# A change to a kernel

A Trainium2 kernel in raw Bass for eight cores. Each change is traced through the code before it is run; then its result is given, and at the end why.

## The inputs

From the reference program:

~~~python
kernel_name = 'mk_seq_postln_d1_jaxref_1024_752de4'
def setup_inputs(seed: int = 0):
    np.random.seed(seed)
    _w = jnp.asarray
    def _L0_attn_setup():
        import jax, jax.numpy as jnp
        import numpy as np
        D_MODEL = 1024
        B, S = (4, 4096)
        def _linear_scan(x_scan, a):
            def combine(l, r):
                al, xl = l
                ar, xr = r
                return (al * ar, ar * xl + xr)
            _, h = jax.lax.associative_scan(combine, (a, x_scan), axis=1)
            return h
        key = jax.random.key(seed)
        ks = jax.random.split(key, 4)
        scale = 1.0 / np.sqrt(D_MODEL)
        return {'x': jax.random.normal(ks[0], (B, S, D_MODEL), dtype=jnp.float32), 'Wg': jax.random.normal(ks[1], (D_MODEL, D_MODEL), dtype=jnp.float32) * scale, 'bg': jnp.zeros((D_MODEL,), dtype=jnp.float32), 'Wv': jax.random.normal(ks[2], (D_MODEL, D_MODEL), dtype=jnp.float32) * scale, 'bv': jnp.zeros((D_MODEL,), dtype=jnp.float32), 'Wd': jax.random.normal(ks[3], (D_MODEL, D_MODEL), dtype=jnp.float32) * scale, 'bd': jnp.ones((D_MODEL,), dtype=jnp.float32)}
    _L0_attn_in = _L0_attn_setup()
    def _L0_ffn_setup():
        import jax, jax.numpy as jnp
        import numpy as np
        DIM = 1024
        def _reference_tuple_inner(x, W_r, W_k, W_v, mu_r, mu_k):
            B, T, C = x.shape
            x_prev = jnp.concatenate([jnp.zeros((B, 1, C), x.dtype), x[:, :-1, :]], axis=1)
            xr = mu_r * x + (1.0 - mu_r) * x_prev
            xk = mu_k * x + (1.0 - mu_k) * x_prev
            r = jax.nn.sigmoid(jnp.einsum('btc,dc->btd', xr, W_r))
            k = jnp.einsum('btc,dc->btd', xk, W_k)
            k_act = jnp.square(jax.nn.relu(k))
            out = r * jnp.einsum('btc,dc->btd', k_act, W_v)
            new_state = x[:, -1, :]
            return (out, new_state)
        key = jax.random.key(seed)
        ks = jax.random.split(key, 6)
        B, T, C = (8, 2048, DIM)
        x = jax.random.normal(ks[0], (B, T, C), dtype=jnp.float32)
        s = 1.0 / np.sqrt(C)
        W_r = jax.random.uniform(ks[1], (C, C), jnp.float32, -s, s)
        W_k = jax.random.uniform(ks[2], (C, C), jnp.float32, -s, s)
        W_v = jax.random.uniform(ks[3], (C, C), jnp.float32, -s, s)
        mu_r = jax.random.uniform(ks[4], (C,), jnp.float32)
        mu_k = jax.random.uniform(ks[5], (C,), jnp.float32)
        return {'x': x, 'W_r': W_r, 'W_k': W_k, 'W_v': W_v, 'mu_r': mu_r, 'mu_k': mu_k}
    _L0_ffn_in = _L0_ffn_setup()
    _d = {
        "L0_attn_x": _L0_attn_in["x"],
        "L0_attn_Wg": _L0_attn_in["Wg"],
        "L0_attn_bg": _L0_attn_in["bg"],
        "L0_attn_Wv": _L0_attn_in["Wv"],
        "L0_attn_bv": _L0_attn_in["bv"],
        "L0_attn_Wd": _L0_attn_in["Wd"],
        "L0_attn_bd": _L0_attn_in["bd"],
        "L0_ffn_W_r": _L0_ffn_in["W_r"],
        "L0_ffn_W_k": _L0_ffn_in["W_k"],
        "L0_ffn_W_v": _L0_ffn_in["W_v"],
        "L0_ffn_mu_r": _L0_ffn_in["mu_r"],
        "L0_ffn_mu_k": _L0_ffn_in["mu_k"],
    }
    _x0 = _d["L0_attn_x"]
    _d["L0_attn_x"] = jax.random.normal(jax.random.fold_in(jax.random.key(seed), 1), (8, 4096, 1024), dtype=_x0.dtype)
    del _x0
    return _d
~~~

## The kernel

This version passes the check below.

~~~python
import contextlib
import numpy as np
import concourse.bass as bass
import concourse.mybir as mybir
from concourse.bass_utils import run_bass_kernel_spmd
F32 = mybir.dt.float32
BF16 = mybir.dt.bfloat16
AF = mybir.ActivationFunctionType
ALU = mybir.AluOpType
D = 1024
NB = 8
T = 8
N = 512
SEQ = T * N
EPS = 1e-5
UNITS = [(t, k) for k in range(NB) for t in (0, 1)] + [(t, k) for t in range(2, T) for k in range(NB)]
UIDX = {tk: u for u, tk in enumerate(UNITS)}
NU = len(UNITS)
NSLOT = NU + NB * T
END = NSLOT + 7
STAT_AT = {0: 17, 1: 22, 2: 27}
STAT_AT.update({t: 8 * t + 9 for t in range(3, T)})
STAT_AT.update({T + t: NU + 8 * t + 9 for t in range(T)})
Q_STATS = {s: q for q, s in STAT_AT.items()}
Q_FIRST = {s + 1: q for q, s in STAT_AT.items()}
Q_SECOND = {s + 2: q for q, s in STAT_AT.items()}
Q_THIRD = {s + 3: q for q, s in STAT_AT.items()}
Q_FOURTH = {s + 4: q for q, s in STAT_AT.items()}
SUM_AT = {}
SQ_AT = {}
for t in range(T):
    for k in range(4):
        free = {1: 18, 2: 23}.get(t, 0)
        SUM_AT.setdefault(max(free, UIDX[(t, 4 + k)] + 1), []).append((t, k))
        SQ_AT.setdefault(max(free, UIDX[(t, 2 * k + 1)] + 2), []).append((t, k))
        SUM_AT.setdefault(NU + 8 * t + 8, []).append((T + t, k))
        SQ_AT.setdefault(NU + 8 * t + (7, 8, 9, 9)[k], []).append((T + t, k))
MIX_AT = {}
for k in range(NB):
    MIX_AT.setdefault(NU - 8 + k, []).append((0, k))
for t in range(1, T):
    for k in range(NB):
        MIX_AT.setdefault(NU + 8 * (t - 1) + min(k, 6), []).append((t, k))
ZUSE = {0: (0, 1), 1: (1, 1), 2: (2, 1), 3: (0, 2), 4: (1, 2), 5: (0, 3), 6: (1, 3), 7: (0, 4)}
def build_nc():
    nc = bass.Bass("TRN2", target_bir_lowering=False)
    xt = nc.dram_tensor("xt", [T, 128, NB * N], F32, kind="ExternalInput").ap()
    wg_d = nc.dram_tensor("wg", [128, 8192], F32, kind="ExternalInput").ap()
    wv_d = nc.dram_tensor("wv", [128, 8192], F32, kind="ExternalInput").ap()
    wd_d = nc.dram_tensor("wd", [128, 8192], F32, kind="ExternalInput").ap()
    wr_d = nc.dram_tensor("wr", [128, 8192], F32, kind="ExternalInput").ap()
    wk_d = nc.dram_tensor("wk", [128, 8192], F32, kind="ExternalInput").ap()
    wo_d = nc.dram_tensor("wvf", [128, 8192], F32, kind="ExternalInput").ap()
    bpk_d = nc.dram_tensor("bpk", [128, 40], F32, kind="ExternalInput").ap()
    yt = nc.dram_tensor("yt", [T, 128, NB * N], F32, kind="ExternalOutput").ap()
    y1d = nc.dram_tensor("y1d", [128, NB * SEQ], F32, kind="Internal").ap()
    y1d3 = y1d.rearrange("p (k n) -> p k n", k=NB)
    es = contextlib.ExitStack()
    with es:
        def sb(name, shape, dt, stack=es):
            return stack.enter_context(nc.sbuf_tensor(name, shape, dt))
        wrb = sb("wrb", [128, 8192], BF16)
        wkb = sb("wkb", [128, 8192], BF16)
        wob = sb("wob", [128, 8192], BF16)
        z0 = sb("z0", [128, NB * (N + 1)], F32)
        z1 = sb("z1", [128, NB * (N + 1)], F32)
        xbf = [sb("xbf0", [128, NB * N], BF16), sb("xbf1", [128, NB * N], BF16)]
        xra = sb("xra", [128, NB * N], BF16)
        y1a = sb("y1a", [128, NB * (N + 1)], F32)
        dif = sb("dif", [128, 2 * N], F32)
        zs = sb("zs", [128, 4 * N], BF16)
        zq = sb("zq", [128, NB * N], BF16)
        var = sb("var", [128, N], F32)
        bpk = sb("bpk_s", [128, 40], F32)
        ones = sb("ones", [128, 128], BF16)
        carry = sb("carry", [128, NB], F32)
        eps = sb("eps", [128, 1], F32)
        part_a = contextlib.ExitStack()
        wgb = sb("wgb", [128, 8192], BF16, part_a)
        wvb = sb("wvb", [128, 8192], BF16, part_a)
        wdb = sb("wdb", [128, 8192], BF16, part_a)
        xres = sb("xres", [128, 4 * N], F32, part_a)
        sg = sb("sg", [128, 3 * N], F32, part_a)
        aa = sb("aa", [128, 3 * N], F32, part_a)
        part_a.close()
        rb = [sb("r0", [128, NB * N], F32), sb("r1", [128, NB * N], F32)]
        kab = [sb("kab0", [128, NB * N], BF16), sb("kab1", [128, NB * N], BF16)]
        xrb = sb("xrb", [128, NB * N], BF16)
        rl = sb("rl", [128, 2 * N], F32)
        bank = [es.enter_context(nc.psum_tensor(f"b{i}", [128, N], F32)) for i in range(6)]
        psm = es.enter_context(nc.psum_tensor("psm", [128, N], F32))
        psq = es.enter_context(nc.psum_tensor("psq", [128, N], F32))
        def sem(name):
            return es.enter_context(nc.semaphore(name))
        s_const, s_bpk = sem("const"), sem("bpk_in")
        s_wa = [sem(f"wa{k}") for k in range(NB)]
        s_wr, s_wk, s_wo = sem("wr_in"), sem("wk_in"), sem("wo_in")
        s_xbf = [sem(f"xbf{i}_in") for i in range(3)]
        s_xres = [sem(f"xres{i}_in") for i in range(4)]
        s_st = [[sem(f"z{i}_out{h}") for h in range(2)] for i in range(3)]
        s_y1 = [sem(f"y1_{k}_in") for k in range(NB)]
        s_yo = [[sem(f"y{i}_out{h}") for h in range(2)] for i in range(2)]
        s_trio, s_grp, s_stat = sem("trio"), sem("grp"), sem("stat")
        s_sg, s_tv, s_sd = sem("sg_done"), sem("tv_done"), sem("sd_done")
        s_msq, s_rs, s_zq = sem("msq"), sem("rs"), sem("zq_done")
        s_rl, s_kab, s_r = sem("rl_done"), sem("kab_done"), sem("r_done")
        s_xs, s_scan, s_var, s_sub, s_app = sem("xs"), sem("scan"), sem("var_done"), sem("sub"), sem("app")
        s_dif, s_mix, s_om = sem("dif_done"), sem("mix"), sem("om")
        s_aff, s_car, s_z, s_zs, s_res = sem("aff"), sem("car"), sem("z_add"), sem("zs_done"), sem("res_add")
        block = es.enter_context(nc.Block())
        zx = wkb[:, :].bitcast(F32)
        y1buf = [y1a, z1]
        xk = [xbf[0], xbf[1]]
        xr = [xra, xrb]
        xin = [xbf[0], xbf[1], xra]
        def blk(t, k):
            return t[:, k * N:(k + 1) * N]
        def ring(t, i, n):
            return t[:, (i % n) * N:(i % n + 1) * N]
        def zcols(q, lo, hi):
            if q >= T:
                return rb[(q - T) % 2][:, lo * N:hi * N]
            if ZUSE[q][0] == 2:
                return zx[:, lo * N:hi * N]
            return (z0, z1)[ZUSE[q][0]][:, lo * N:hi * N]
        def z3(q, h):
            return zcols(q, 4 * h, 4 * h + 4).rearrange("p (k n) -> p k n", k=4)
        def y1now(t, k):
            return y1buf[t % 2][:, k * (N + 1) + 1:(k + 1) * (N + 1)]
        def y1prev(t, k):
            return y1buf[t % 2][:, k * (N + 1):k * (N + 1) + N]
        mean4 = bass.AP(psm, 0, [[N, 128], [0, 4], [1, N]])
        rstd4 = bass.AP(psq, 0, [[N, 128], [0, 4], [1, N]])
        def wt(w, k, kc):
            return w[:, (k * 8 + kc) * 128:(k * 8 + kc + 1) * 128]
        @block.sync
        def _(sp):
            sp.dma_start(out=bpk[:, :], in_=bpk_d).then_inc(s_bpk, 16)
            def load_res(u):
                t, k = UNITS[u]
                if u >= 4:
                    sp.wait_ge(s_z, u - 3)
                sp.dma_start(out=ring(xres, u, 4), in_=xt[t][:, k * N:(k + 1) * N]).then_inc(s_xres[u % 4], 16)
            def load_y1(t, k):
                b, n = ZUSE[t]
                sp.wait_ge(s_st[b][k // 4], 16 * n)
                if t == 0:
                    sp.wait_ge(s_const, 4)
                    sp.dma_start(out=y1now(0, k), in_=y1d3[:, k, 0:N]).then_inc(s_y1[k], 16)
                    return
                b, n = ZUSE[t - 1]
                sp.wait_ge(s_st[b][k // 4], 16 * n)
                if t == 1:
                    sp.wait_ge(s_st[1][0], 16 * ZUSE[6][1])
                    sp.wait_ge(s_st[1][1], 16 * ZUSE[6][1])
                else:
                    sp.wait_ge(s_res, 8 * (t - 2) + k + 1)
                sp.dma_start(out=y1buf[t % 2][:, k * (N + 1):(k + 1) * (N + 1)],
                             in_=y1d3[:, k, t * N - 1:(t + 1) * N]).then_inc(s_y1[k], 16)
            def store(q, h):
                sp.wait_ge(s_app, 2 * q + h + 1)
                if q < T:
                    sp.dma_start(out=y1d3[:, 4 * h:4 * h + 4, q * N:(q + 1) * N],
                                 in_=z3(q, h)).then_inc(s_st[ZUSE[q][0]][h], 16)
                else:
                    sp.dma_start(out=yt[q - T][:, 4 * h * N:(4 * h + 4) * N],
                                 in_=zcols(q, 4 * h, 4 * h + 4)).then_inc(s_yo[(q - T) % 2][h], 16)
            for u in range(3):
                load_res(u)
            for s in range(END):
                if s + 3 < NU:
                    load_res(s + 3)
                if s in Q_THIRD:
                    store(Q_THIRD[s], 0)
                if s in Q_FOURTH:
                    store(Q_FOURTH[s], 1)
                if s == 40:
                    for k in range(NB):
                        load_y1(0, k)
                if s == NU - 1:
                    for k in range(NB):
                        load_y1(1, k)
                if s >= NU and (s - NU) // 8 + 1 < T:
                    t, j = (s - NU) // 8 + 1, (s - NU) % 8
                    if t >= 2:
                        for k in ((0, 1, 2), (3, 4), (5, 6, 7))[j] if j < 3 else ():
                            load_y1(t, k)
            for i in range(2):
                for h in range(2):
                    sp.wait_ge(s_yo[i][h], 16 * (T // 2))
        @block.gpsimd
        def _(g):
            g.memset(ones[:, :], 1.0 / D).then_inc(s_const, 1)
            g.memset(carry[:, :], 0.0).then_inc(s_const, 1)
            g.memset(eps[:, :], EPS).then_inc(s_const, 1)
            g.memset(bass.AP(y1a, 0, [[NB * (N + 1), 128], [N + 1, NB]]), 0.0).then_inc(s_const, 1)
            def load_x(t, h):
                if t >= 3:
                    last = UIDX[(t - 3, NB - 1)]
                    g.wait_ge(s_trio, 3 * last + 3)
                g.dma_start(out=xin[t % 3][:, 4 * h * N:(4 * h + 4) * N],
                            in_=xt[t][:, 4 * h * N:(4 * h + 4) * N]).then_inc(s_xbf[t % 3], 16)
            def load_wa(k):
                cols = slice(k * 1024, (k + 1) * 1024)
                g.dma_start(out=wgb[:, cols], in_=wg_d[:, cols]).then_inc(s_wa[k], 16)
                g.dma_start(out=wvb[:, cols], in_=wv_d[:, cols]).then_inc(s_wa[k], 16)
                g.dma_start(out=wdb[:, cols], in_=wd_d[:, cols]).then_inc(s_wa[k], 16)
            load_x(0, 0)
            load_x(0, 1)
            load_wa(0)
            load_x(1, 0)
            load_x(1, 1)
            for k in range(1, NB):
                load_wa(k)
                if k == 4:
                    load_x(2, 0)
                    load_x(2, 1)
            def affine(u):
                g.wait_ge(s_sd, u + 1)
                g.tensor_scalar(out=ring(aa, u, 3), in0=ring(aa, u, 3), scalar1=0.998, scalar2=0.001,
                                op0=ALU.mult, op1=ALU.add).then_inc(s_aff, 1)
            def z_add(u):
                t, k = UNITS[u]
                g.wait_ge(s_scan, u + 1)
                zb = zcols(t, k, k + 1)
                g.tensor_copy(out=carry[:, k:k + 1], in_=zb[:, N - 1:N]).then_inc(s_car, 1)
                g.wait_ge(s_car, u + 1)
                g.wait_ge(s_xres[u % 4], 16 * (u // 4 + 1))
                g.tensor_tensor(out=zb, in0=zb, in1=ring(xres, u, 4), op=ALU.add).then_inc(s_z, 1)
            def pair_sum(q, k):
                if q < T:
                    g.wait_ge(s_z, UIDX[(q, 4 + k)] + 1)
                else:
                    g.wait_ge(s_res, 8 * (q - T) + 4 + k + 1)
                if q >= 1:
                    g.wait_ge(s_stat, q)
                g.tensor_tensor(out=blk(zs, k), in0=zcols(q, k, k + 1), in1=zcols(q, 4 + k, 5 + k),
                                op=ALU.add).then_inc(s_zs, 1)
            def res_add(t, k):
                g.wait_ge(s_om, 8 * t + k + 1)
                zb = blk(rb[t % 2], k)
                g.tensor_tensor(out=zb, in0=zb, in1=y1now(t, k), op=ALU.add).then_inc(s_res, 1)
            for s in range(END):
                if s < NU:
                    affine(s)
                if 1 <= s <= NU:
                    z_add(s - 1)
                if NU < s <= NSLOT:
                    t, j = (s - 1 - NU) // 8, (s - 1 - NU) % 8
                    for i in range(3 * j, 3 * j + 3):
                        if i >= 16:
                            res_add(t, i - 16)
                for q, k in SUM_AT.get(s, ()):
                    pair_sum(q, k)
                if s in (16, 17, 25, 33, 41):
                    t = {16: 3, 17: 4, 25: 5, 33: 6, 41: 7}[s]
                    load_x(t, 0)
                    load_x(t, 1)
                if s == 19:
                    for c in range(4):
                        cols = slice(c * 2048, (c + 1) * 2048)
                        g.dma_start(out=wrb[:, cols], in_=wr_d[:, cols]).then_inc(s_wr, 16)
                if s == 21:
                    for c in range(4):
                        cols = slice(c * 2048, (c + 1) * 2048)
                        g.dma_start(out=wob[:, cols], in_=wo_d[:, cols]).then_inc(s_wo, 16)
                if s == 35:
                    g.wait_ge(s_st[2][0], 16)
                    g.wait_ge(s_st[2][1], 16)
                    for c in range(4):
                        cols = slice(c * 2048, (c + 1) * 2048)
                        g.dma_start(out=wkb[:, cols], in_=wk_d[:, cols]).then_inc(s_wk, 16)
        @block.scalar
        def _(a):
            a.wait_ge(s_bpk, 16)
            a.wait_ge(s_const, 4)
            def evac(u):
                t, k = UNITS[u]
                b = 3 * (u % 2)
                if u >= 3:
                    a.wait_ge(s_scan, u - 2)
                a.wait_ge(s_trio, 3 * u + 1)
                a.activation(out=ring(sg, u, 3), in_=bank[b][:, :], func=AF.Sigmoid,
                             bias=bpk[:, k:k + 1]).then_inc(s_sg, 1)
                a.wait_ge(s_trio, 3 * u + 2)
                a.activation(out=bank[b + 1][:, :], in_=bank[b + 1][:, :], func=AF.Tanh,
                             bias=bpk[:, 8 + k:9 + k]).then_inc(s_tv, 1)
                a.wait_ge(s_trio, 3 * u + 3)
                a.activation(out=ring(aa, u, 3), in_=bank[b + 2][:, :], func=AF.Sigmoid,
                             bias=bpk[:, 16 + k:17 + k]).then_inc(s_sd, 1)
            def square(q, p):
                if q < T:
                    a.wait_ge(s_z, UIDX[(q, 2 * p + 1)] + 1)
                else:
                    a.wait_ge(s_res, 8 * (q - T) + 2 * p + 2)
                if q >= 1:
                    a.wait_ge(s_stat, q)
                a.activation(out=zq[:, 2 * p * N:(2 * p + 2) * N], in_=zcols(q, 2 * p, 2 * p + 2),
                             func=AF.Square).then_inc(s_zq, 1)
            def square_mean(q):
                a.wait_ge(s_stat, q + 1)
                a.activation(out=var[:, :], in_=psm[:, :], func=AF.Square).then_inc(s_msq, 1)
            def rstd(q):
                a.wait_ge(s_var, q + 1)
                a.activation(out=var[:, :], in_=var[:, :], func=AF.Ln, bias=eps[:, 0:1]).then_inc(s_msq, 1)
                a.wait_ge(s_msq, 2 * q + 2)
                a.activation(out=psq[:, :], in_=var[:, :], func=AF.Exp, scale=-0.5).then_inc(s_rs, 1)
            def relu(n):
                t, k = n // 8, n % 8
                gidx = 24 * t + k
                a.wait_ge(s_grp, gidx + 1)
                if n >= 2:
                    a.wait_ge(s_kab, n - 1)
                a.activation(out=ring(rl, n, 2), in_=bank[gidx % 6][:, :], func=AF.Relu).then_inc(s_rl, 1)
            def relu_square(n):
                t, k = n // 8, n % 8
                a.wait_ge(s_rl, n + 1)
                if t >= 2:
                    a.wait_ge(s_grp, 24 * (t - 2) + 24)
                a.activation(out=blk(kab[t % 2], k), in_=ring(rl, n, 2), func=AF.Square).then_inc(s_kab, 1)
            def gate(n):
                t, k = n // 8, n % 8
                gidx = 24 * t + 8 + k
                a.wait_ge(s_grp, gidx + 1)
                if t >= 2:
                    a.wait_ge(s_yo[t % 2][k // 4], 16 * (t // 2))
                a.activation(out=blk(rb[t % 2], k), in_=bank[gidx % 6][:, :], func=AF.Sigmoid).then_inc(s_r, 1)
            for s in range(END):
                if s in Q_FIRST:
                    square_mean(Q_FIRST[s])
                if s < NU:
                    evac(s)
                elif s < NSLOT:
                    t, j = (s - NU) // 8, (s - NU) % 8
                    for i in range(3 * j, 3 * j + 3):
                        if i < 8:
                            relu(8 * t + i)
                            if i >= 1:
                                relu_square(8 * t + i - 1)
                        elif i < 16:
                            if i == 8:
                                relu_square(8 * t + 7)
                            gate(8 * t + i - 8)
                for q, p in SQ_AT.get(s, ()):
                    square(q, p)
                if s in Q_FIRST:
                    rstd(Q_FIRST[s])
        @block.vector
        def _(v):
            v.wait_ge(s_bpk, 16)
            v.wait_ge(s_const, 4)
            def product(u):
                b = 3 * (u % 2)
                v.wait_ge(s_sg, u + 1)
                v.wait_ge(s_tv, u + 1)
                v.tensor_tensor(out=ring(sg, u, 3), in0=ring(sg, u, 3), in1=bank[b + 1][:, :],
                                op=ALU.mult).then_inc(s_xs, 1)
            def scan(u):
                t, k = UNITS[u]
                v.wait_ge(s_aff, u + 1)
                v.wait_ge(s_xs, u + 1)
                if t >= 1:
                    v.wait_ge(s_car, UIDX[(t - 1, k)] + 1)
                b, n = ZUSE[t]
                if n >= 2:
                    v.wait_ge(s_st[b][k // 4], 16 * (n - 1))
                v.tensor_tensor_scan(out=zcols(t, k, k + 1), data0=ring(aa, u, 3), data1=ring(sg, u, 3),
                                     initial=carry[:, k:k + 1], op0=ALU.mult, op1=ALU.add).then_inc(s_scan, 1)
            def variance(q):
                v.wait_ge(s_msq, 2 * q + 1)
                v.tensor_tensor(out=var[:, :], in0=psq[:, :], in1=var[:, :],
                                op=ALU.subtract).then_inc(s_var, 1)
            def centre(q, h):
                v.wait_ge(s_zs, 4 * q + 4)
                v.wait_ge(s_zq, 4 * q + 4)
                v.tensor_tensor(out=z3(q, h), in0=z3(q, h), in1=mean4, op=ALU.subtract).then_inc(s_sub, 1)
            def scale(q, h):
                v.wait_ge(s_rs, q + 1)
                v.wait_ge(s_sub, 2 * q + h + 1)
                v.tensor_tensor(out=z3(q, h), in0=z3(q, h), in1=rstd4, op=ALU.mult).then_inc(s_app, 1)
            def mix(t, k):
                n = 8 * t + k
                v.wait_ge(s_y1[k], 16 * (t + 1))
                v.tensor_tensor(out=ring(dif, n, 2), in0=y1now(t, k), in1=y1prev(t, k),
                                op=ALU.subtract).then_inc(s_dif, 1)
                v.wait_ge(s_dif, n + 1)
                if t < 2:
                    v.wait_ge(s_trio, 3 * UIDX[(6 + t, NB - 1)] + 3)
                else:
                    v.wait_ge(s_grp, 24 * (t - 2) + 8)
                v.scalar_tensor_tensor(out=blk(xk[t % 2], k), in0=ring(dif, n, 2), scalar=bpk[:, 32 + k:33 + k],
                                       in1=y1prev(t, k), op0=ALU.mult, op1=ALU.add).then_inc(s_mix, 1)
                if t == 1:
                    v.wait_ge(s_z, NU)
                elif t >= 2:
                    v.wait_ge(s_grp, 24 * (t - 2) + 16)
                v.scalar_tensor_tensor(out=blk(xr[t % 2], k), in0=ring(dif, n, 2), scalar=bpk[:, 24 + k:25 + k],
                                       in1=y1prev(t, k), op0=ALU.mult, op1=ALU.add).then_inc(s_mix, 1)
            def gated(t, k):
                gidx = 24 * t + 16 + k
                v.wait_ge(s_r, 8 * t + k + 1)
                v.wait_ge(s_grp, gidx + 1)
                zb = blk(rb[t % 2], k)
                v.tensor_tensor(out=zb, in0=zb, in1=bank[gidx % 6][:, :], op=ALU.mult).then_inc(s_om, 1)
            for s in range(END):
                if s in Q_FIRST:
                    variance(Q_FIRST[s])
                if s < NU:
                    product(s)
                    scan(s)
                elif s < NSLOT:
                    t, j = (s - NU) // 8, (s - NU) % 8
                    for i in range(3 * j, 3 * j + 3):
                        if i >= 16:
                            gated(t, i - 16)
                if s in Q_FIRST:
                    centre(Q_FIRST[s], 0)
                if s in Q_SECOND:
                    centre(Q_SECOND[s], 1)
                if s in Q_THIRD:
                    scale(Q_THIRD[s], 0)
                if s in Q_FOURTH:
                    scale(Q_FOURTH[s], 1)
                for t, k in MIX_AT.get(s, ()):
                    mix(t, k)
        @block.tensor
        def _(p):
            p.wait_ge(s_const, 4)
            def trio(u):
                t, k = UNITS[u]
                b = 3 * (u % 2)
                p.wait_ge(s_wa[k], 48)
                p.wait_ge(s_xbf[t % 3], 32 * (t // 3 + 1))
                for gi, (w, freed) in enumerate(((wgb, s_sg), (wvb, s_xs), (wdb, s_sd))):
                    if u >= 2:
                        p.wait_ge(freed, u - 1)
                    for kc in range(NB):
                        mm = p.matmul(out=bank[b + gi][:, :], lhsT=wt(w, k, kc), rhs=blk(xin[t % 3], kc),
                                      start=(kc == 0), stop=(kc == NB - 1))
                    mm.then_inc(s_trio, 1)
            def group(t, i):
                gidx = 24 * t + i
                kind, k = i // 8, i % 8
                old = gidx - 6
                if old < 0:
                    u = NU - 2 + gidx // 3
                    p.wait_ge((s_sg, s_xs, s_sd)[gidx % 3], u + 1)
                else:
                    p.wait_ge((s_rl, s_r, s_om)[old % 24 // 8], 8 * (old // 24) + old % 8 + 1)
                w = (wkb, wrb, wob)[kind]
                rhs = (xk[t % 2], xr[t % 2], kab[t % 2])[kind]
                if t == 0 and k == 0:
                    p.wait_ge((s_wk, s_wr, s_wo)[kind], 64)
                for kc in range(NB):
                    if kind == 0 and k == 0:
                        p.wait_ge(s_mix, 16 * t + 2 * kc + 1)
                    if kind == 1 and k == 0:
                        p.wait_ge(s_mix, 16 * t + 2 * kc + 2)
                    if kind == 2 and k == 0:
                        p.wait_ge(s_kab, 8 * t + kc + 1)
                    mm = p.matmul(out=bank[gidx % 6][:, :], lhsT=wt(w, k, kc), rhs=blk(rhs, kc),
                                  start=(kc == 0), stop=(kc == NB - 1))
                mm.then_inc(s_grp, 1)
            def stats(q):
                if q >= 1:
                    p.wait_ge(s_app, 2 * q)
                for k in range(4):
                    p.wait_ge(s_zs, 4 * q + k + 1)
                    p.matmul(out=psm[:, :], lhsT=ones[:, :], rhs=blk(zs, k), start=(k == 0), stop=(k == 3))
                for k in range(NB):
                    p.wait_ge(s_zq, 4 * q + k // 2 + 1)
                    mm = p.matmul(out=psq[:, :], lhsT=ones[:, :], rhs=blk(zq, k), start=(k == 0), stop=(k == NB - 1))
                mm.then_inc(s_stat, 1)
            for s in range(END):
                if s < NU:
                    trio(s)
                elif s < NSLOT:
                    t, j = (s - NU) // 8, (s - NU) % 8
                    for i in range(3 * j, 3 * j + 3):
                        group(t, i)
                if s in Q_STATS:
                    stats(Q_STATS[s])
    return nc
def slab_lin(w):
    return np.ascontiguousarray(
        np.asarray(w, np.float32).reshape(8, 128, 8, 128)
        .transpose(1, 2, 0, 3).reshape(128, 8192))
def kernel(L0_attn_x, L0_attn_Wg, L0_attn_bg, L0_attn_Wv, L0_attn_bv, L0_attn_Wd,
           L0_attn_bd, L0_ffn_W_r, L0_ffn_W_k, L0_ffn_W_v, L0_ffn_mu_r, L0_ffn_mu_k):
    x = np.asarray(L0_attn_x, dtype=np.float32)
    B = x.shape[0]
    packs = [np.asarray(a, np.float32).reshape(NB, 128).T
             for a in (L0_attn_bg, L0_attn_bv, L0_attn_bd, L0_ffn_mu_r, L0_ffn_mu_k)]
    bpk = np.ascontiguousarray(np.concatenate(packs, axis=1))
    shared = {
        "wg": slab_lin(L0_attn_Wg),
        "wv": slab_lin(L0_attn_Wv),
        "wd": slab_lin(L0_attn_Wd),
        "wr": slab_lin(np.asarray(L0_ffn_W_r, np.float32).T),
        "wk": slab_lin(np.asarray(L0_ffn_W_k, np.float32).T),
        "wvf": slab_lin(np.asarray(L0_ffn_W_v, np.float32).T),
        "bpk": bpk,
    }
    nc = build_nc()
    in_maps = []
    for b in range(B):
        m = dict(shared)
        m["xt"] = np.ascontiguousarray(
            x[b].reshape(T, N, NB, 128).transpose(0, 3, 2, 1)).reshape(T, 128, NB * N)
        in_maps.append(m)
    res = run_bass_kernel_spmd(nc, in_maps, core_ids=list(range(B)))
    out = np.empty((B, SEQ, D), dtype=np.float32)
    for b in range(B):
        out[b] = np.asarray(res.results[b]["yt"]).reshape(T, 128, NB, N).transpose(0, 3, 2, 1).reshape(SEQ, D)
    return out
~~~

## The check

Each version is built for the chip and then run in the instruction-level simulator with its race detector on. The run must end, and the outputs must be finite and agree with the reference within bounds. A version can fail by a data race, a semaphore race, a deadlock, NaN or inf, wrong values, a read of memory that it has not written, or a refusal by the build. The simulator fills memory that was never written with NaN and refuses most reads of bytes that still belong to an earlier tile.

## Change 1, to the kernel above

~~~diff
--- before.py
+++ after.py
@@ -17,10 +17,12 @@
 UIDX = {tk: u for u, tk in enumerate(UNITS)}
 NU = len(UNITS)
 NSLOT = NU + NB * T
-END = NSLOT + 7
+END = NSLOT
+LAST = T - 1
+H = N // 2
 STAT_AT = {0: 17, 1: 22, 2: 27}
 STAT_AT.update({t: 8 * t + 9 for t in range(3, T)})
-STAT_AT.update({T + t: NU + 8 * t + 9 for t in range(T)})
+STAT_AT.update({T + t: NU + 8 * t + 9 for t in range(T - 1)})
 Q_STATS = {s: q for q, s in STAT_AT.items()}
 Q_FIRST = {s + 1: q for q, s in STAT_AT.items()}
 Q_SECOND = {s + 2: q for q, s in STAT_AT.items()}
@@ -33,8 +35,9 @@
         free = {1: 18, 2: 23}.get(t, 0)
         SUM_AT.setdefault(max(free, UIDX[(t, 4 + k)] + 1), []).append((t, k))
         SQ_AT.setdefault(max(free, UIDX[(t, 2 * k + 1)] + 2), []).append((t, k))
-        SUM_AT.setdefault(NU + 8 * t + 8, []).append((T + t, k))
-        SQ_AT.setdefault(NU + 8 * t + (7, 8, 9, 9)[k], []).append((T + t, k))
+        if t < LAST:
+            SUM_AT.setdefault(NU + 8 * t + 8, []).append((T + t, k))
+            SQ_AT.setdefault(NU + 8 * t + (7, 8, 9, 9)[k], []).append((T + t, k))
 MIX_AT = {}
 for k in range(NB):
     MIX_AT.setdefault(NU - 8 + k, []).append((0, k))
@@ -107,6 +110,9 @@
         s_xs, s_scan, s_var, s_sub, s_app = sem("xs"), sem("scan"), sem("var_done"), sem("sub"), sem("app")
         s_dif, s_mix, s_om = sem("dif_done"), sem("mix"), sem("om")
         s_aff, s_car, s_z, s_zs, s_res = sem("aff"), sem("car"), sem("z_add"), sem("zs_done"), sem("res_add")
+        s_rend, s_zsv, s_end_st, s_end_sq = sem("res_end"), sem("zs_end"), sem("end_stat"), sem("end_msq")
+        s_end_var, s_end_ln, s_end_rs = sem("end_var"), sem("end_ln"), sem("end_rs")
+        s_end_sub, s_end_app, s_end_out = sem("end_sub"), sem("end_app"), sem("end_out")
         block = es.enter_context(nc.Block())
         zx = wkb[:, :].bitcast(F32)
         y1buf = [y1a, z1]
@@ -127,8 +133,21 @@
             return zcols(q, 4 * h, 4 * h + 4).rearrange("p (k n) -> p k n", k=4)
         def y1now(t, k):
             return y1buf[t % 2][:, k * (N + 1) + 1:(k + 1) * (N + 1)]
+        def half1(k, h):
+            first = k * (N + 1) + 1 + h * H
+            return y1buf[LAST % 2][:, first:first + H]
         def y1prev(t, k):
             return y1buf[t % 2][:, k * (N + 1):k * (N + 1) + N]
+        rend = rb[LAST % 2]
+        endv = var
+        def cols(h):
+            return slice(h * H, (h + 1) * H)
+        def half(t, k, h):
+            return t[:, k * N + h * H:k * N + (h + 1) * H]
+        def halves(t, k, n, h):
+            return t[:, k * N:(k + n) * N].rearrange("p (k n) -> p k n", k=n)[:, :, h * H:(h + 1) * H]
+        def over4(t, h):
+            return bass.AP(t, h * H, [[N, 128], [0, 4], [1, H]])
         mean4 = bass.AP(psm, 0, [[N, 128], [0, 4], [1, N]])
         rstd4 = bass.AP(psq, 0, [[N, 128], [0, 4], [1, N]])
         def wt(w, k, kc):
@@ -185,9 +204,16 @@
                     if t >= 2:
                         for k in ((0, 1, 2), (3, 4), (5, 6, 7))[j] if j < 3 else ():
                             load_y1(t, k)
+            yl = yt[LAST].rearrange("p (k n) -> p k n", k=NB)
+            for h in range(2):
+                for j in range(2):
+                    sp.wait_ge(s_end_app, 2 * h + j + 1)
+                    sp.dma_start(out=yl[:, 4 * j:4 * j + 4, cols(h)],
+                                 in_=halves(rend, 4 * j, 4, h)).then_inc(s_end_out, 16)
             for i in range(2):
                 for h in range(2):
-                    sp.wait_ge(s_yo[i][h], 16 * (T // 2))
+                    sp.wait_ge(s_yo[i][h], 16 * (T // 2 - i))
+            sp.wait_ge(s_end_out, 64)
         @block.gpsimd
         def _(g):
             g.memset(ones[:, :], 1.0 / D).then_inc(s_const, 1)
@@ -248,7 +274,7 @@
                 if NU < s <= NSLOT:
                     t, j = (s - 1 - NU) // 8, (s - 1 - NU) % 8
                     for i in range(3 * j, 3 * j + 3):
-                        if i >= 16:
+                        if i >= 16 and t < LAST:
                             res_add(t, i - 16)
                 for q, k in SUM_AT.get(s, ()):
                     pair_sum(q, k)
@@ -270,6 +296,22 @@
                     for c in range(4):
                         cols = slice(c * 2048, (c + 1) * 2048)
                         g.dma_start(out=wkb[:, cols], in_=wk_d[:, cols]).then_inc(s_wk, 16)
+            def res_half(j):
+                h, k = j // 8, j % 8
+                g.wait_ge(s_om, 8 * LAST + j + 1)
+                zb = half(rend, k, h)
+                g.tensor_tensor(out=zb, in0=zb, in1=half1(k, h), op=ALU.add).then_inc(s_res, 1)
+            def pair_half(h, k):
+                g.wait_ge(s_res, 8 * LAST + 8 * h + 4 + k + 1)
+                if k == 0 and h == 0:
+                    g.wait_ge(s_stat, 2 * T - 1)
+                g.tensor_tensor(out=half(zs, k, h), in0=half(rend, k, h), in1=half(rend, 4 + k, h),
+                                op=ALU.add).then_inc(s_zs, 1)
+            for h in range(2):
+                for k in range(NB - h):
+                    res_half(8 * h + k)
+                    if k >= 4 and (h == 0 or k < 6):
+                        pair_half(h, k - 4)
         @block.scalar
         def _(a):
             a.wait_ge(s_bpk, 16)
@@ -345,6 +387,28 @@
                     square(q, p)
                 if s in Q_FIRST:
                     rstd(Q_FIRST[s])
+            def square_half(h, k, n, added, count):
+                a.wait_ge(added, count)
+                if h == 0 and k == 0:
+                    a.wait_ge(s_stat, 2 * T - 1)
+                a.activation(out=halves(zq, k, n, h), in_=halves(rend, k, n, h), func=AF.Square).then_inc(s_zq, 1)
+            def statistics(h):
+                a.wait_ge(s_end_st, h + 1)
+                a.activation(out=endv[:, cols(h)], in_=psm[:, cols(h)], func=AF.Square).then_inc(s_end_sq, 1)
+                a.wait_ge(s_end_var, h + 1)
+                a.activation(out=endv[:, cols(h)], in_=endv[:, cols(h)], func=AF.Ln,
+                             bias=eps[:, 0:1]).then_inc(s_end_ln, 1)
+                a.wait_ge(s_end_ln, h + 1)
+                a.activation(out=psq[:, cols(h)], in_=endv[:, cols(h)], func=AF.Exp,
+                             scale=-0.5).then_inc(s_end_rs, 1)
+            for k in range(0, NB, 2):
+                square_half(0, k, 2, s_res, 8 * LAST + k + 2)
+            statistics(0)
+            for k in range(0, 6, 2):
+                square_half(1, k, 2, s_res, 8 * LAST + 8 + k + 2)
+            square_half(1, 6, 1, s_res, 8 * LAST + 8 + 7)
+            square_half(1, 7, 1, s_rend, 1)
+            statistics(1)
         @block.vector
         def _(v):
             v.wait_ge(s_bpk, 16)
@@ -411,7 +475,7 @@
                 elif s < NSLOT:
                     t, j = (s - NU) // 8, (s - NU) % 8
                     for i in range(3 * j, 3 * j + 3):
-                        if i >= 16:
+                        if i >= 16 and t < LAST:
                             gated(t, i - 16)
                 if s in Q_FIRST:
                     centre(Q_FIRST[s], 0)
@@ -423,6 +487,51 @@
                     scale(Q_FOURTH[s], 1)
                 for t, k in MIX_AT.get(s, ()):
                     mix(t, k)
+            def gated_half(j):
+                h, k = j // 8, j % 8
+                v.wait_ge(s_r, 8 * LAST + k + 1)
+                v.wait_ge(s_grp, 24 * LAST + 16 + j + 1)
+                zb = half(rend, k, h)
+                v.tensor_tensor(out=zb, in0=zb, in1=bank[(24 * LAST + 16 + j) % 6][:, 0:H],
+                                op=ALU.mult).then_inc(s_om, 1)
+            def variance_half(h):
+                v.wait_ge(s_end_sq, h + 1)
+                v.tensor_tensor(out=endv[:, cols(h)], in0=psq[:, cols(h)], in1=endv[:, cols(h)],
+                                op=ALU.subtract).then_inc(s_end_var, 1)
+            def centre_half(h, j):
+                zb = halves(rend, 4 * j, 4, h)
+                v.tensor_tensor(out=zb, in0=zb, in1=over4(psm, h), op=ALU.subtract).then_inc(s_end_sub, 1)
+            def scale_half(h, j):
+                v.wait_ge(s_end_rs, h + 1)
+                v.wait_ge(s_end_sub, 2 * h + j + 1)
+                zb = halves(rend, 4 * j, 4, h)
+                v.tensor_tensor(out=zb, in0=zb, in1=over4(psq, h), op=ALU.mult).then_inc(s_end_app, 1)
+            for j in range(11):
+                gated_half(j)
+            variance_half(0)
+            gated_half(11)
+            centre_half(0, 0)
+            gated_half(12)
+            centre_half(0, 1)
+            gated_half(13)
+            scale_half(0, 0)
+            gated_half(14)
+            gated_half(15)
+            v.wait_ge(s_om, 8 * LAST + 16)
+            v.tensor_tensor(out=half(rend, 7, 1), in0=half(rend, 7, 1), in1=half1(7, 1),
+                            op=ALU.add).then_inc(s_rend, 1)
+            v.wait_ge(s_res, 8 * LAST + 15)
+            v.tensor_tensor(out=half(zs, 2, 1), in0=half(rend, 2, 1), in1=half(rend, 6, 1),
+                            op=ALU.add).then_inc(s_zsv, 1)
+            v.wait_ge(s_rend, 1)
+            v.tensor_tensor(out=half(zs, 3, 1), in0=half(rend, 3, 1), in1=half(rend, 7, 1),
+                            op=ALU.add).then_inc(s_zsv, 1)
+            scale_half(0, 1)
+            variance_half(1)
+            centre_half(1, 0)
+            centre_half(1, 1)
+            scale_half(1, 0)
+            scale_half(1, 1)
         @block.tensor
         def _(p):
             p.wait_ge(s_const, 4)
@@ -477,9 +586,44 @@
                 elif s < NSLOT:
                     t, j = (s - NU) // 8, (s - NU) % 8
                     for i in range(3 * j, 3 * j + 3):
-                        group(t, i)
+                        if i < 16 or t < LAST:
+                            group(t, i)
                 if s in Q_STATS:
                     stats(Q_STATS[s])
+            def out_half(j):
+                h, k = j // 8, j % 8
+                gidx = 24 * LAST + 16 + j
+                if j < 6:
+                    p.wait_ge(s_r, 8 * LAST + j + 3)
+                else:
+                    p.wait_ge(s_om, 8 * LAST + j - 5)
+                for kc in range(NB):
+                    if j == 0:
+                        p.wait_ge(s_kab, 8 * LAST + kc + 1)
+                    mm = p.matmul(out=bank[gidx % 6][:, 0:H], lhsT=wt(wob, k, kc), rhs=half(kab[LAST % 2], kc, h),
+                                  start=(kc == 0), stop=(kc == NB - 1))
+                mm.then_inc(s_grp, 1)
+            def stat_half(h):
+                if h == 0:
+                    p.wait_ge(s_app, 2 * (2 * T - 1))
+                for k in range(4):
+                    if h == 1 and k >= 2:
+                        p.wait_ge(s_zsv, k - 1)
+                    else:
+                        p.wait_ge(s_zs, 4 * (2 * T - 1) + 4 * h + k + 1)
+                    p.matmul(out=psm[:, cols(h)], lhsT=ones[:, :], rhs=half(zs, k, h), start=(k == 0), stop=(k == 3))
+                for k in range(NB):
+                    first = 4 * (2 * T - 1) + 4 * h
+                    p.wait_ge(s_zq, first + (k // 2 + 1 if (h == 0 or k < 6) else k - 2))
+                    mm = p.matmul(out=psq[:, cols(h)], lhsT=ones[:, :], rhs=half(zq, k, h),
+                                  start=(k == 0), stop=(k == NB - 1))
+                mm.then_inc(s_end_st, 1)
+            for j in range(11):
+                out_half(j)
+            stat_half(0)
+            for j in range(11, 16):
+                out_half(j)
+            stat_half(1)
     return nc
 def slab_lin(w):
     return np.ascontiguousarray(
~~~

### Trace

1. Hunks in order.
- Constants: `END` drops from 135 to 128; `STAT_AT`, `SUM_AT` and `SQ_AT` lose q=15; `H`=256, `LAST`=7.
- Ten new semaphores (`s_rend`, `s_zsv`, `s_end_*`).
- Helpers `half1`, `half`, `halves`, `over4`, `cols`; `rend`=`rb[1]`, `endv`=`var`.
- Sync: four tail stores from `rend` to `yt[7]`; final `s_yo` waits changed; `s_end_out` 64.
- GpSimd: `res_add` skipped for t=7; `res_half` and `pair_half` added.
- Scalar: `square_half` and `statistics` on `zq`, `var`, `psm`, `psq`.
- Vector: `gated` skipped for t=7; half versions of gate, variance, centre, scale; three adds.
- Tensor: groups 16..23 of t=7 replaced by `out_half` (banks gidx%6) and `stat_half` (`psm`, `psq`).

2. Shorter loop. q=14 has `STAT_AT` 64+48+9=121, so its later stages fall on 122..125, all below 128. `SUM_AT` 120 and `SQ_AT` up to 121 fit. GpSimd's s=128 trip held only t=7 work, which is now skipped. The last `res_add` of t=6 is at s=120. No needed trip is lost.

3. Counts at loop end: `s_stat` 15, `s_app` 30, `s_zs` 60, `s_zq` 60, `s_om` 56, `s_res` 56, `s_r` 64, `s_kab` 64, `s_grp` 24·7+16=184. `s_yo[0][h]` gets tiles 0, 2, 4, 6, which is 64; `s_yo[1][h]` gets 1, 3, 5, which is 48. These match `16 * (T // 2 - i)`. Four tail stores give 64.

4. The name `cols` in the GpSimd body is assigned locally as a slice, and the new GpSimd functions call only `half` and `half1`. The other engines see the outer function. The name resolves in each.

5. Bank reuse in `out_half`. j=0 has gidx 184 and bank 4, last written by gidx 178 (gate k=2, n=58); the wait is `s_r` ≥ 56+3=59, which matches. j=5 has old gidx 183, n=63, and waits 64. j=6 reuses bank 4 after `gated_half(0)` and waits `s_om` ≥ 57. j=15 waits 66, the increment of `gated_half(9)`. `gated_half(j)` waits `s_grp` ≥ 185+j, the increment of `out_half(j)`. The rotating banks are ordered.

6. GpSimd tail. `res_half(j)` waits `s_om` ≥ 57+j and raises `s_res` to 57+j, for j=0..14, ending at 71. `pair_half(0,0)` waits 61, which is `res_half(4)`, and `s_stat` ≥ 15 frees `zs`. `pair_half(1,0)` waits 69 and (1,1) waits 70. `s_zs` reaches 61..64 and then 65, 66. `stat_half(1)` waits 65 and 66, then `s_zsv` 1 and 2. `half1` reads `z1`, whose load `mix(7,k)` waited for, ahead of `gated_half` on Vector; `s_om` carries that to GpSimd. All counts agree.

7. Scalar tail. h=0 waits `s_res` 58, 60, 62, 64 and raises `s_zq` to 61..64. h=1 waits 66, 68, 70, 71 and `s_rend` 1, raising it to 65..69. `stat_half(1)` has first=64: k=5 waits 67, k=6 waits 68, k=7 waits 69. These match too.

8. Can the tail deadlock? `variance_half(0)` follows `gated_half(10)` and needs `s_end_sq` 1, which needs `stat_half(0)`. That follows `out_half(10)`, which waits `s_om` 61, and it needs `s_res` 64, which comes from `gated_half(7)`. `out_half(11..15)` need `s_om` ≤ 66, reached already. `stat_half(1)` needs `s_zsv` 2, issued by Vector after `gated_half(15)`. `scale_half(0,1)` needs only `s_end_rs` 1 and `s_end_sub` 2. Every wait is met.

9. `centre_half` has no wait of its own. `variance_half(h)` before it waited `s_end_sq` ≥ h+1. That follows `s_end_st`, which follows the `s_zs`, `s_zsv` and `s_zq` waits, so the readers of `rend` half h have completed before it is overwritten. This is closed by `v.wait_ge(s_end_sq, h + 1)`.

10. Sharing `psm` and `psq` between halves. Each is `[128, 512]` fp32, one 2 KiB bank on all four quadrants; h=0 uses columns 0..255 and h=1 uses 256..511. The Trainium skill, page "PSUM — Partial Sum Buffer", states that two engines on one bank × quadrant collide even at disjoint columns, reads against reads included, and that guarding must go by bank. `start=True` of h=1 clears only bits, not data, so the h=0 values survive that. The question is whether the engines are kept apart.

11. `stat_half(1)` against h=0 readers. For h=1 the `s_app` wait is skipped. The `psm` matmuls k=0 and k=1 wait only `s_zs` 65 and 66, after `out_half(15)`, which waited `s_om` ≥ 66 (`gated_half(9)`). `s_zs` 66 follows `s_res` 70, which follows `s_om` 70, `gated_half(13)`. That instruction comes after `centre_half(0,0)` and `centre_half(0,1)` in Vector's queue, and `s_zs` 65 follows only `gated_half(12)`, which is queued before `centre_half(0,1)`. So the k=0 matmul into `psm[:, 256:512]` has no order against `centre_half(0,1)` reading `psm` columns 0..255. The chain through two GpSimd instructions makes overlap unlikely in time, but no semaphore orders the pair.

12. The `psq` bank is more exposed. Vector issues the add that makes `s_zsv` 2 and, directly afterwards, `scale_half(0, 1)`, which reads `over4(psq, 0)`, 4×256 elements per partition. Its waits, `s_end_rs` 1 and `s_end_sub` 2, are already met. Tensor, released by `s_zsv` 2, runs the k=3 matmul into `psm` and then the `psq[:, cols(1)]` matmuls, whose first waits (`s_zq` 65..67) follow `s_res` 66..70 and do not involve `s_end_app`. No line in `stat_half(1)` waits for `s_end_app` ≥ 2. Tensor writes the `psq` bank just as Vector reads it: both are released by the same event. This is a PSUM bank conflict with nothing ordering it.

13. Remaining PSUM pairs. In `statistics(0)` Scalar's read of `psm` completes before `s_end_sq` 1, ahead of `centre_half(0,0)`. The Exp write into `psq` follows `s_end_var`, so `variance_half` has finished reading; `scale_half` waits `s_end_rs`. `stat_half(0)` waits `s_app` 30, which frees both banks from q=14. For h=1 the same chain holds, and `scale_half(0,1)` precedes `variance_half(1)` on Vector.

14. Operands. GpSimd touches only SBUF. Each new Vector instruction has at most one PSUM input, and the PSUM write from Scalar is fp32. Matmul outputs are 256 columns in one bank. Stores move 1 KiB runs from SBUF, each after `s_end_app` 1..4. No SBUF is added, and every byte of `rend`, `zs` and `zq` read has a writer above.

15. Weighing. Counts, banks 0..5 and progress close. What stays open is the shared-bank access of step 12 (Tensor writing `psq` columns 256..511 against `scale_half(0,1)` reading 0..255), with step 11 as an earlier, narrower case on `psm`. The bytes are disjoint, so a byte-level check would find nothing and the values in the simulator would be right; how finely the simulator's detector tracks PSUM the Trainium skill does not say. By the hardware rule the pair is a bank conflict, so the forecast is a data race.

Verdict before the run: it fails with a data race (chance of passing: 30 in 100).

### Result

The version failed with a data race.

~~~text
PsumBankConflict: PSUM bank conflict (core 0): PE WRITE(psm) and the earlier DVE READ(psm) both use PSUM bank 6, partitions 0-31, and nothing orders them: the earlier instruction is DVE instruction #467 and engine PE is only synchronized with DVE instructions through #466.
Prior Instruction I-3981 : DVE TensorTensor out=[dt.float32@r1_set+2048:[[4096, 128], [512, 4], [1, 256]]] in=[dt.float32@r1_set+2048:[[4096, 128], [512, 4], [1, 256]], dt.float32@psm_set:[[512, 128], [0, 4], [1, 256]]] op=AluOpType.subtract  update:S[end_sub]++1
Current Instruction I-8261 :  PE Matmult out=[dt.float32@psm_set+256:[[512, 128], [1, 256]]] in=[dt.bfloat16@zs_set+256:[[2048, 128], [1, 256]], dt.bfloat16@ones_set:[[128, 128], [1, 128]]] start_tensor_calc=True stop_tensor_calc=False tile_size=(128, 128) tile_position=(0, 0) 
~~~

## Trying a fix

Step 11 found this pair: I-8261 is `stat_half(1)`'s first matmul at `psm+256`, and DVE #467 is `centre_half(0, 1)` reading `psm`. PE is synchronized only through #466, `gated_half(12)`. Step 12's `psq` pair has the same slip. Each bank needs a wait for its last half-0 reader.

~~~diff
--- before.py
+++ after.py
@@ -607,4 +607,6 @@
                 if h == 0:
                     p.wait_ge(s_app, 2 * (2 * T - 1))
+                else:
+                    p.wait_ge(s_end_sub, 2)
                 for k in range(4):
                     if h == 1 and k >= 2:
@@ -615,4 +617,6 @@
                 for k in range(NB):
                     first = 4 * (2 * T - 1) + 4 * h
+                    if h == 1 and k == 0:
+                        p.wait_ge(s_end_app, 2)
                     p.wait_ge(s_zq, first + (k // 2 + 1 if (h == 0 or k < 6) else k - 2))
                     mm = p.matmul(out=psq[:, cols(h)], lhsT=ones[:, :], rhs=half(zq, k, h),
~~~

`s_end_sub` 2 follows both half-0 centres and Scalar's `psm` read; `s_end_app` 2 follows both half-0 scales and the Exp. Neither needs `stat_half(1)`: `scale_half(0, 1)` stands ahead of `variance_half(1)`, so no cycle forms. Counts 3 and 4 come only after `s_end_sq` 2 or `s_end_rs` 2, after both waits. The remaining risk is a later fault that the first message hid; none shows in the half-1 chain. Chance of passing: 90 in 100.

The patched version passed the check.

The patched version passed, though not on a chip. The patch cures the fault: `s_end_sub` 2 covers the half-0 readers of `psm`, and `s_end_app` 2 those of `psq`. The half-1 matmuls into `psm` now wait for `centre_half(0, 1)` and those into `psq` for `scale_half(0, 1)`; the `psm` matmuls may still run beside `scale_half(0, 1)`, which reads the other bank. The column halves and the shared banks stay. No run tested the `psq` wait alone, so its need rests on step 12. The code shows no further place to mend.

## Why change 1 failed

The deciding rule is in the Trainium skill, page "PSUM — Partial Sum Buffer": two engines may not access one bank × quadrant unordered, even at disjoint columns. Before the change, `p.wait_ge(s_app, 2 * q)` in `stats` held both banks until the previous scales were done; `stat_half` kept such a wait only under `if h == 0`. By that page, accesses that do overlap on a chip bring status 1004 and wrong reads; whether these would was not run.

The trace in hindsight. Step 11 decided it, with the rule of step 10: it named the very pair that was reported. Step 15 led with the `psq` pair of step 12 and called step 11 the earlier case, and the earlier one is what the message shows. The result settles the doubt in step 15: the detector flags two unordered accesses by different engines to one bank and quadrant although their bytes are disjoint. The `psq` pair follows from the code, but no message shows it; the patched version orders it as well.

To carry over. When a stage is split into column halves that overlap in time and share a PSUM tensor of one bank, check that any two accesses by different engines to the same bank and quadrant, reads included, are ordered. Here that means ordering the second half's first matmul into the bank after every Vector or Scalar access of the first half to it; disjoint columns do not separate them.
